# A change to a kernel

A Trainium2 kernel in raw Bass. Each change is traced through the code before it is run; then its result is given, and at the end why.

## The inputs

From the reference program:

~~~python
kernel_name = 'mk_conv_preact_d2_conv_nchw96_4a6551'
~~~

The reference program's inputs, by name, type and shape:

~~~text
x: float32 [32, 96, 128, 128]
L0_conv_w1: float32 [24, 96]
L0_conv_gamma: float32 [24]
L0_conv_beta: float32 [24]
L0_conv_running_mean: float32 [24]
L0_conv_running_var: float32 [24]
L0_conv_w2: float32 [864, 24]
L0_conv_b2: float32 [864]
L0_conv_bias: float32 [96]
L1_conv_diff_metric: float32 [96, 2, 2]
~~~

## The kernel

This version passes the check below. Parts that the changes do not touch are left out, as marked.

~~~python
from contextlib import ExitStack
import math
import concourse.bass as bass
from concourse import mybir
F32 = mybir.dt.float32
F16 = mybir.dt.float16
ALU = mybir.AluOpType
ACT = mybir.ActivationFunctionType
AX = mybir.AxisListType
B, C, H, W = 32, 96, 128, 128
G = 32
GC = C // G
IMG = H * W
RED = C // 4
EPS = 1e-5
QB = 4
QUADS = B // QB
XB = 8
XCHUNKS = B // XB
BANK = 512
K0 = 3
P0 = -(-H // K0)
W0 = P0 * K0
K1 = 9
REACH = K1 // 2
STRIPS = 4
SR = H // STRIPS
TR, TCOL = 16, 8
HALVES = SR // TR
TILES = W // TCOL
OR, OC = TR + K1 - 1, TCOL + K1 - 1
BC = BANK // TR
BANKS = HALVES * W // BC
FILL = 4
FILLS = HALVES * TILES // FILL
NC = BC
NCHUNKS = W // NC
SUBS = SR * W // 512
PADDED = H + 2 * B
LOOP = 6
TURNS = C // LOOP
LEAD = 6
SX = 2.0 ** 8
SW = 2.0 ** 16
ALPHA = 0.65
C1 = 1.0 / math.gamma(1.0 + 1.0 / ALPHA)
C2 = math.sqrt(2.0 * C1)
VAL = 3.0 * (-2.0 + (1.0 + 2.0 * ALPHA) * C2) / ((1.0 + 2.0 * ALPHA) * (-2.0 * C1 + 3.0 * C2))
GAUSS = VAL / (4.0 * math.pi * C1)
POISSON = (1.0 - VAL) * math.gamma(1.5) / math.pi ** 1.5 * C2
CHUNKS = 4
CHUNK = IMG // CHUNKS
BN = 512
STATS = CHUNK // BN
def statistics_block(nc, ctx, t, d, sem):
    def sb(name, shape, dt=F32):
        return ctx.enter_context(nc.sbuf_tensor(name, shape, dt))
# ... lines 58 to 68 left out
    ps = ctx.enter_context(nc.psum_tensor("ps_small", [H, 512], F32))
    pwide = ctx.enter_context(nc.psum_tensor("ps_wide", [H, 2, 512], F32))
# ... lines 71 to 81 left out
    def _(sp):
        for dst, src in ((group_sum, d["group_sum"]), (w1rep, d["w1rep"]), (bnvec, d["bnvec"]),
                         (first_of_group, d["first_of_group"]),
                         *((t[n], d[n]) for n in ("biasb", "dm", "y0", "y1", "mask0", "mask1", "classes",
                                                  "w2rot", "average", "ident"))):
            sp.dma_start(dst[:], src).then_inc(consts_loaded, 16)
        for i in range(CHUNKS):
            sp.dma_start(piece[i][:], d["xs"][0, :, i * CHUNK:(i + 1) * CHUNK]).then_inc(piece_loaded[i], 16)
        with sp.Fori(1, B) as b:
            for i in range(CHUNKS):
                sp.wait_ge(piece_read, CHUNKS * (b - 1) + i + 1)
                sp.dma_start(piece[i][:], d["xs"][bass.ds(b, 1), :, i * CHUNK:(i + 1) * CHUNK]
                             .rearrange("a c n -> (a c) n")).then_inc(piece_loaded[i], 16)
    @block.vector
    def _(dve):
        count = [0]
        def link(ins):
            count[0] += 1
            ins.then_inc(chain, 1)
            dve.wait_ge(chain, count[0])
        with dve.Fori(0, B) as b:
            for i in range(CHUNKS):
                dve.wait_ge(piece_loaded[i], 16 * b + 16)
                for j in range(STATS):
                    ins = dve.bn_stats(bn[:, bass.ds(b, 1), i * STATS + j, :].rearrange("c a s -> c (a s)"),
                                       piece[i][:, j * BN:(j + 1) * BN])
                ins.then_inc(piece_read, 1)
        dve.wait_ge(piece_read, B * CHUNKS)
        for b in range(B):
            ins = dve.bn_aggr(mv[:, b, :], bn[:, b, :, :].rearrange("c n s -> c (n s)"))
        link(ins)
        s = small
        dve.tensor_copy(s["t1"][:], mv[:, :, 0]).then_inc(to_psum, 1)
        dve.wait_ge(psum_ready, 1)
        link(dve.tensor_scalar(s["gmean"][:], ps[0:C, 0:B], 1.0 / GC, None, ALU.mult))
        link(dve.tensor_tensor(s["dev"][:], mv[:, :, 0], s["gmean"][:], ALU.subtract))
        link(dve.tensor_tensor(s["t2"][:], s["dev"][:], s["dev"][:], ALU.mult))
        dve.tensor_tensor(s["var"][:], s["t2"][:], mv[:, :, 1], ALU.add).then_inc(to_psum, 1)
        dve.wait_ge(psum_ready, 2)
        dve.tensor_scalar(s["vare"][:], ps[0:C, B:2 * B], 1.0 / GC, EPS, ALU.mult, ALU.add).then_inc(to_act, 1)
        dve.wait_ge(act_done, 1)
        link(dve.reciprocal(s["rs"][:], s["sd"][:]))
        link(dve.tensor_tensor(s["t1"][:], s["rs"][:], s["rs"][:], ALU.mult))
        link(dve.tensor_tensor(s["t2"][:], s["t1"][:], s["vare"][:], ALU.mult))
        link(dve.tensor_scalar(s["t1"][:], s["t2"][:], -0.5, 1.5, ALU.mult, ALU.add))
        link(dve.tensor_tensor(s["hm"][:], s["rs"][:], s["t1"][:], ALU.mult))
        link(dve.tensor_copy(s["rs"][:], s["hm"][:]))
        dve.tensor_tensor(s["pooled"][:], s["dev"][:], s["rs"][:], ALU.mult).then_inc(to_psum, 1)
        dve.wait_ge(consts_loaded, 16 * 14)
        dve.tensor_scalar(col["rve"][:], bnvec[:, 3:4], EPS, None, ALU.add).then_inc(to_act, 1)
        dve.wait_ge(act_done, 2)
        link(dve.reciprocal(col["rr"][:], col["rsd"][:]))
        link(dve.tensor_tensor(col["c1"][:], col["rr"][:], col["rr"][:], ALU.mult))
        link(dve.tensor_tensor(col["c2"][:], col["c1"][:], col["rve"][:], ALU.mult))
        link(dve.tensor_scalar(col["c1"][:], col["c2"][:], -0.5, 1.5, ALU.mult, ALU.add))
        link(dve.tensor_tensor(col["c2"][:], col["rr"][:], col["c1"][:], ALU.mult))
        link(dve.tensor_tensor(col["bnscale"][:], col["c2"][:], bnvec[:, 0:1], ALU.mult))
        dve.wait_ge(psum_ready, 3)
        dve.tensor_scalar(s["hlin"][:], ps[0:C, 2 * B:3 * B], bnvec[:, 2:3], col["bnscale"][:, 0:1],
                          ALU.subtract, ALU.mult).then_inc(to_act, 1)
        dve.wait_ge(act_done, 3)
        link(dve.tensor_scalar(s["hm"][:], s["hsig"][:], bnvec[:, 4:5], bnvec[:, 5:6], ALU.mult, ALU.add))
        fog = first_of_group[:].unsqueeze(2).broadcast_to([C, G, B])
        dve.tensor_tensor(wide[:], fog, s["gmean"][:].unsqueeze(1).broadcast_to([C, G, B]), ALU.mult).then_inc(to_psum, 1)
        dve.wait_ge(psum_ready, 4)
        pw = pwide[:].rearrange("p a n -> p (a n)")
        link(dve.tensor_scalar(t["negmean"][:], pw, -1.0, None, ALU.mult))
        dve.tensor_tensor(wide[:], fog, s["rs"][:].unsqueeze(1).broadcast_to([C, G, B]), ALU.mult).then_inc(to_psum, 1)
        dve.wait_ge(psum_ready, 5)
        link(dve.tensor_tensor(t["hidden"][:], pw[0:C, :].rearrange("p (g b) -> p g b", b=B),
                               s["hm"][:].unsqueeze(1).broadcast_to([C, G, B]), ALU.mult))
        hid = t["hidden"][:].rearrange("p g b -> p (g b)")
        link(dve.tensor_scalar(hid, hid, bnvec[:, 6:7], None, ALU.add))
    @block.scalar
    def _(act):
        act.wait_ge(to_act, 1)
        nc.scalar.activation(small["sd"][:], small["vare"][:], ACT.Sqrt).then_inc(act_done, 1)
        act.wait_ge(to_act, 2)
        nc.scalar.activation(col["rsd"][:], col["rve"][:], ACT.Sqrt).then_inc(act_done, 1)
        act.wait_ge(to_act, 3)
        nc.scalar.activation(small["hsig"][:], small["hlin"][:], ACT.Sigmoid, bias=bnvec[:, 1:2]).then_inc(act_done, 1)
    @block.gpsimd
    def _(pool):
        nc.gpsimd.memset(ones[:], 1.0).then_inc(ones_set, 1)
    @block.tensor
    def _(pe):
        pe.wait_ge(consts_loaded, 16 * 14)
        pe.wait_ge(ones_set, 1)
        steps = ((group_sum, small["t1"], 0), (group_sum, small["var"], B), (w1rep, small["pooled"], 2 * B))
        for n, (lhs, rhs, at) in enumerate(steps):
            pe.wait_ge(to_psum, n + 1)
            nc.tensor.matmul(ps[0:C, at:at + B], lhs[:], rhs[:], start=True, stop=True).then_inc(psum_ready, 1)
        for n in range(2):
            pe.wait_ge(to_psum, 4 + n)
            for a in range(2):
                ins = nc.tensor.matmul(pwide[:, a, :], ones[:], wide[:].rearrange("c g b -> c (g b)")[:, a * 512:(a + 1) * 512],
                                       start=True, stop=True)
            ins.then_inc(psum_ready, 1)
def main_block(nc, ctx, t, d, sem):
    def sb(name, shape, dt=F32):
        return ctx.enter_context(nc.sbuf_tensor(name, shape, dt))
    xt = [sb(f"xt{k}", [H, XB, W]) for k in range(XCHUNKS)]
    band0 = [sb(f"band0_{i}", [H, QB * K0, W0]) for i in range(2)]
    wmix = [sb(f"wmix{i}", [C, B * K0 * K0]) for i in range(2)]
    wrow = [sb(f"wrow{i}", [H, B * K0 * K0]) for i in range(2)]
    x1row = sb("x1row", [H, B, W])
    strip = [sb(f"strip{j}", [H, SR, W]) for j in range(LOOP)]
    norm = [sb(f"norm{i}", [H, NC // TCOL, SR, TCOL]) for i in range(2)]
    tile_hi = sb("tile_hi", [H, HALVES * TILES, PADDED], F16)
    tile_lo = sb("tile_lo", [H, HALVES * TILES, PADDED], F16)
    taps_hi = [sb(f"taps_hi{i}", [H, OC, OR], F16) for i in range(2)]
    taps_lo = [sb(f"taps_lo{i}", [H, OC, OR], F16) for i in range(2)]
    zr = [sb(f"zr{i}", [H, OR]) for i in range(2)]
    zc = [sb(f"zc{i}", [H, OC]) for i in range(2)]
    za, zb, zd, ze = (sb(n, [H, OC * OR]) for n in ("za", "zb", "zd", "ze"))
    bnp = sb("bnp", [H, GC * SUBS, 6])
    n_sub = GC * SUBS
    dvp = sb("dvp", [H, n_sub, 2])
    sqp = sb("sqp", [H, n_sub, 2])
# ... lines 201 to 204 left out
    def psum(name, shape):
        return ctx.enter_context(nc.psum_tensor(name, shape, F32))
    p0 = [psum(f"p0_{i}", [H, QB, W]) for i in range(2)]
    pt = [psum(f"pt{i}", [H, FILL, H]) for i in range(2)]
    p1 = [psum(f"p1_{i}", [H, BC, TR]) for i in range(2)]
    pw = psum("pw", [H, BANK])
    pst = psum("pst", [H, BANK])
    x_loaded = [sem(f"x_loaded{k}") for k in range(XCHUNKS)]
    centred = sem("centred")
    mixed = sem("mixed")
    taps0_ready = sem("taps0_ready")
    wrow_copied = sem("wrow_copied")
    band0_built = sem("band0_built")
# ... lines 218 to 229 left out
    scale_chain = sem("scale_chain")
    scales_ready = sem("scales_ready")
    norm_done = sem("norm_done")
    turned = sem("turned")
    hi_done = sem("hi_done")
    lo_done = sem("lo_done")
    pads_zero = sem("pads_zero")
    r2_chain = sem("r2_chain")
    r2_ready = sem("r2_ready")
    s_ready = sem("s_ready")
    root_ready = sem("root_ready")
    taps_chain = sem("taps_chain")
    conv1_bank = sem("conv1_bank")
    evac1_done = sem("evac1_done")
    stored = [sem(f"stored{j}") for j in range(LOOP)]
    block = ctx.enter_context(nc.Block())
    def tiles_of(f):
        first = f % HALVES * TILES + f // HALVES * FILL
        return slice(first, first + FILL)
    def banks_over(f):
        return HALVES * min(f // HALVES + 2, W // BC)
    def known(v):
        return isinstance(v, int)
    class Unit:
        def __init__(self, turn, j):
            self.turn, self.j = turn + j // LOOP, j % LOOP
            self.u = LOOP * self.turn + self.j
            self.slot = self.j % 2
            self.c = self.j % GC
            self.group = LOOP // GC * self.turn + self.j // GC
            self.gslot = self.j // GC % 2
            self.real = not known(self.u) or 0 <= self.u < C
    def need(eng, s, value):
        if not known(value) or value > 0:
            eng.wait_ge(s, value)
    def units(eng, step):
        for j in range(-LEAD, LOOP):
            step(j // LOOP, j % LOOP)
        with eng.Fori(1, TURNS - 1) as turn:
            for j in range(LOOP):
                now = eng.alloc_register(f"turn_of_step{j}")
                eng.reg_mov(now, turn)
                step(eng.snap(now, min_val=1, max_val=TURNS - 2), j)
        for j in range(LOOP):
            step(TURNS - 1, j)
    @block.sync
    def _(sp):
        def load(v):
            for k in range(XCHUNKS):
                need(sp, conv0_quad, QUADS * (v.u - 1) + XB // QB * (k + 1))
                src = d["x_rows"][bass.ds(v.u, 1), :, XB * k:XB * (k + 1), :]
                sp.dma_start(xt[k][:], src.rearrange("a h b w -> h (a b) w")).then_inc(x_loaded[k], 16)
        def store(v):
            need(sp, evac1_done, BANKS * (v.u + 1))
            for q in range(STRIPS):
                dst = d["out_strips"][bass.ds(v.u, 1), q, :, :]
                sp.dma_start(dst.rearrange("a b n -> (a b) n"),
                             strip[v.j][B * q:B * (q + 1), :, :].rearrange("p r w -> p (r w)")).then_inc(stored[v.j], 16)
        def step(turn, j):
            a, o = Unit(turn, j), Unit(turn, j + 6)
            if o.real:
                load(o)
            if a.real:
                store(a)
        units(sp, step)
        for s in stored:
            sp.wait_ge(s, 16 * STRIPS * TURNS)
    @block.scalar
    def _(act):
        def centre(v, k):
            need(act, x_loaded[k], 16 * (v.u + 1))
            for b in range(XB):
                ins = nc.scalar.activation(xt[k][:, b, :], xt[k][:, b, :], ACT.Identity,
                                           bias=t["negmean"][:, bass.ds(B * v.group + XB * k + b, 1)])
            ins.then_inc(centred, 1)
        def root(v):
            need(act, vare_ready, v.group + 1)
            nc.scalar.activation(col["sd"][:], col["vare"][:], ACT.Sqrt).then_inc(sd_ready, 1)
        def normalise(v, k):
            need(act, scales_ready, v.group + 1)
            need(act, turned, FILLS * v.u + HALVES * (k - 1))
            nc.scalar.activation(norm[k % 2][:].rearrange("p i r s -> p r i s"),
                                 strip[v.j][:, :, NC * k:NC * (k + 1)].rearrange("p r (i s) -> p r i s", s=TCOL),
                                 ACT.Identity, bias=offset[v.gslot][:, 0:1],
                                 scale=scale[v.gslot][:, 0:1]).then_inc(norm_done, 1)
        def high(v, f):
            need(act, turned, FILLS * v.u + f + 1)
            need(act, conv1_bank, BANKS * (v.u - 1) + banks_over(f))
            nc.scalar.activation(tile_hi[:, tiles_of(f), B:B + H], pt[f % 2][:], ACT.Copy).then_inc(hi_done, 1)
        def tap_parts(v):
            need(act, s_ready, v.u + 1)
            nc.scalar.activation(zb[:], za[:], ACT.Sqrt).then_inc(root_ready, 1)
            need(act, taps_chain, 9 * v.u)
            nc.scalar.activation(ze[:], zd[:], ACT.Exp, scale=-1.0 / (4.0 * C1)).then_inc(root_ready, 1)
        def step(turn, j):
            a, n, w, o = Unit(turn, j), Unit(turn, j + 1), Unit(turn, j + 5), Unit(turn, j + 6)
            if a.real:
                high(a, 4)
                high(a, 5)
            if w.real:
                centre(w, 2)
            if a.real:
                high(a, 6)
                high(a, 7)
            if n.real:
                tap_parts(n)
            if w.real:
                centre(w, 3)
            if n.real:
                if j % GC == GC - 1:
                    root(n)
                normalise(n, 0)
                normalise(n, 1)
                high(n, 0)
                high(n, 1)
            if o.real:
                centre(o, 0)
            if n.real:
                normalise(n, 2)
                high(n, 2)
                high(n, 3)
            if o.real:
                centre(o, 1)
            if n.real:
                normalise(n, 3)
        units(act, step)
    @block.gpsimd
    def _(pool):
        def mix(v):
            need(pool, taps0_ready, v.u - 1)
            shape = [C, B, K0 * K0]
            w2c = t["w2rot"][:, bass.ds(K0 * K0 * v.u, K0 * K0)]
            hid = t["hidden"][:].rearrange("k g b -> k (g b)")[:, bass.ds(B * v.group, B)]
            nc.gpsimd.tensor_tensor(wmix[v.slot][:].rearrange("k (b r) -> k b r", b=B),
                                    w2c.unsqueeze(1).broadcast_to(shape),
                                    hid.unsqueeze(2).broadcast_to(shape), ALU.mult).then_inc(mixed, 1)
        def band(v, q):
            need(pool, wrow_copied, v.u + 1)
            need(pool, conv0_quad, QUADS * v.u + q - 1)
            n = QB * K0
            shape = [H, n, P0, K0]
            taps = wrow[v.slot][:, q * n * K0:(q + 1) * n * K0].rearrange("p (n j) -> p n j", j=K0)
            nc.gpsimd.tensor_tensor(band0[q % 2][:].rearrange("p n (a j) -> p n a j", j=K0),
                                    t["mask0"][:].rearrange("p (a j) -> p a j", j=K0).unsqueeze(1).broadcast_to(shape),
                                    taps.unsqueeze(2).broadcast_to(shape), ALU.mult).then_inc(band0_built, 1)
        def distance(v):
            base = 6 * v.u
            full = [H, OC, OR]
            def entry(i, n):
                return t["dm"][:, bass.ds(4 * v.u + i, 1)].broadcast_to([H, n])
            need(pool, r2_ready, v.u)
            for i in range(2):
                nc.gpsimd.tensor_tensor(zr[i][:], entry(2 * i, OR), t["y0"][:], ALU.mult)
                ins = nc.gpsimd.tensor_tensor(zc[i][:], entry(2 * i + 1, OC), t["y1"][:], ALU.mult)
                ins.then_inc(r2_chain, 1)
            need(pool, taps_chain, 9 * v.u)
            for i, z in enumerate((za, zd)):
                need(pool, r2_chain, base + 2 + i)
                nc.gpsimd.tensor_tensor(z[:].rearrange("p (x y) -> p x y", x=OC), zr[i][:].unsqueeze(1).broadcast_to(full),
                                        zc[i][:].unsqueeze(2).broadcast_to(full), ALU.add).then_inc(r2_chain, 1)
            for i, z in enumerate((za, zd)):
                need(pool, r2_chain, base + 3 + i)
                nc.gpsimd.tensor_tensor(z[:], z[:], z[:], ALU.mult).then_inc(r2_chain, 1)
            need(pool, r2_chain, base + 6)
            nc.gpsimd.tensor_tensor(zd[:], za[:], zd[:], ALU.add).then_inc(r2_ready, 1)
        def step(turn, j):
            n, w, o = Unit(turn, j + 1), Unit(turn, j + 5), Unit(turn, j + 6)
            for q in range(QUADS):
                if w.real:
                    band(w, q)
                if q == 0 and n.real:
                    distance(n)
                if q == 1 and o.real:
                    mix(o)
        units(pool, step)
    @block.vector
    def _(dve):
        def copy_wrow(v):
            need(dve, taps0_ready, v.u + 1)
            need(dve, band0_built, QUADS * (v.u - 1))
            dve.tensor_copy(wrow[v.slot][:], pw[:, 0:B * K0 * K0]).then_inc(wrow_copied, 1)
        def evac0(v, q):
            need(dve, conv0_quad, QUADS * v.u + q + 1)
            if q == 0:
                need(dve, stripped, XCHUNKS * v.u)
            mean = t["negmean"][:, bass.ds(B * v.group + QB * q, QB)].unsqueeze(2).broadcast_to([H, QB, W])
            dve.scalar_tensor_tensor(x1row[:, QB * q:QB * (q + 1), :], p0[q % 2][:], t["biasb"][:, bass.ds(v.u, 1)],
                                     mean, ALU.add, ALU.subtract).then_inc(evac0_done, 1)
        def turn_rows(v, i):
            if i == 0:
                need(dve, evac0_done, QUADS * (v.u + 1))
                need(dve, stored[v.j], 16 * STRIPS * v.turn)
            cols = slice(W // XCHUNKS * i, W // XCHUNKS * (i + 1))
            dve.transpose(strip[v.j][:, :, cols].rearrange("p r w -> p w r"),
                          x1row[:, :, cols].rearrange("p b w -> p w b")).then_inc(stripped, 1)
        def stats(v, i):
            if i == 0:
                need(dve, stripped, XCHUNKS * (v.u + 1))
                if v.c == 0:
                    need(dve, var_local, v.group)
            rows = SR // SUBS
            dve.bn_stats(bnp[:, SUBS * v.c + i, :], strip[v.j][:, rows * i:rows * (i + 1), :]
                         .rearrange("p r w -> p (r w)")).then_inc(bn_done, 1)
        def local_mean(v):
            need(dve, bn_done, SUBS * GC * (v.group + 1))
            need(dve, mean_ready, v.group)
            dve.tensor_reduce(col["msum"][:], bnp[:, :, 1:6:3], AX.XY, ALU.add).then_inc(mean_local, 1)
        def local_var(v):
            base = 3 * v.group
            need(dve, mean_ready, v.group + 1)
            need(dve, scales_ready, v.group)
            dve.tensor_copy(col["gm"][:], pst[:, 0:1]).then_inc(mean_chain, 1)
            need(dve, mean_chain, base + 1)
            dve.tensor_scalar(dvp[:], bnp[:, :, 1:6:3], col["gm"][:, 0:1], None, ALU.subtract).then_inc(mean_chain, 1)
            need(dve, mean_chain, base + 2)
            dve.tensor_tensor(sqp[:], dvp[:], dvp[:], ALU.mult).then_inc(mean_chain, 1)
            need(dve, mean_chain, base + 3)
            dve.scalar_tensor_tensor(vap[:], bnp[:, :, 2:6:3], 2.0 / BANK, sqp[:], ALU.mult, ALU.add).then_inc(var_sum, 1)
            need(dve, var_sum, v.group + 1)
            dve.tensor_reduce(col["vsum"][:], vap[:], AX.XY, ALU.add).then_inc(var_local, 1)
        def scales(v, part):
            base = 5 * v.group
            if part == 0:
                need(dve, var_ready, v.group + 1)
                dve.tensor_scalar(col["vare"][:], pst[:, 1:2], EPS, None, ALU.add).then_inc(vare_ready, 1)
                return
            need(dve, vare_ready, v.group + 1)
            need(dve, sd_ready, v.group + 1)
            dve.reciprocal(col["rs"][:], col["sd"][:]).then_inc(scale_chain, 1)
            need(dve, scale_chain, base + 1)
            dve.tensor_tensor(col["s1"][:], col["rs"][:], col["rs"][:], ALU.mult).then_inc(scale_chain, 1)
            need(dve, scale_chain, base + 2)
            dve.tensor_tensor(col["s2"][:], col["s1"][:], col["vare"][:], ALU.mult).then_inc(scale_chain, 1)
            need(dve, scale_chain, base + 3)
            dve.tensor_scalar(col["s3"][:], col["s2"][:], -0.5 * SX, 1.5 * SX, ALU.mult, ALU.add).then_inc(scale_chain, 1)
            need(dve, scale_chain, base + 4)
            need(dve, norm_done, NCHUNKS * GC * (v.group - 1))
            dve.tensor_tensor(scale[v.gslot][:], col["rs"][:], col["s3"][:], ALU.mult).then_inc(scale_chain, 1)
            need(dve, scale_chain, base + 5)
            dve.scalar_tensor_tensor(offset[v.gslot][:], col["gm"][:], -1.0, scale[v.gslot][:], ALU.mult,
                                     ALU.mult).then_inc(scales_ready, 1)
        def low(v, f):
            need(dve, hi_done, FILLS * v.u + f + 1)
            need(dve, conv1_bank, BANKS * (v.u - 1) + banks_over(f))
            dve.tensor_tensor(tile_lo[:, tiles_of(f), B:B + H], pt[f % 2][:], tile_hi[:, tiles_of(f), B:B + H],
                              ALU.subtract).then_inc(lo_done, 1)
        def tap_sum(v):
            need(dve, r2_ready, v.u + 1)
            dve.tensor_scalar(za[:], zd[:], C2 * C2, None, ALU.add).then_inc(s_ready, 1)
        def taps1(v, first, last):
            base = 9 * v.u
            taps_h = taps_hi[v.slot][:].rearrange("p x y -> p (x y)")
            taps_l = taps_lo[v.slot][:].rearrange("p x y -> p (x y)")
            steps = (
                lambda: dve.reciprocal(zd[:], zb[:]),
                lambda: dve.tensor_tensor(zd[:], zd[:], za[:], ALU.mult),
                lambda: dve.tensor_tensor(zb[:], zb[:], zd[:], ALU.add),
                lambda: dve.tensor_tensor(zb[:], zb[:], za[:], ALU.mult),
                lambda: dve.reciprocal(zd[:], zb[:]),
                lambda: dve.scalar_tensor_tensor(ze[:], ze[:], GAUSS / (2.0 * POISSON), zd[:], ALU.mult, ALU.add),
                lambda: dve.scalar_tensor_tensor(zb[:], ze[:], 2.0 * POISSON * SW, t["mask1"][:], ALU.mult, ALU.mult),
                lambda: dve.tensor_copy(taps_h, zb[:]),
                lambda: dve.tensor_tensor(taps_l, zb[:], taps_h, ALU.subtract),
            )
            for k in range(first, last):
                if k == 0:
                    need(dve, root_ready, 2 * v.u + 2)
                need(dve, taps_chain, base + k)
                steps[k]().then_inc(taps_chain, 1)
        def evac1(v, i):
            need(dve, conv1_bank, BANKS * v.u + i + 1)
            w, h = divmod(i, HALVES)
            part = strip[v.j][:, TR * h:TR * (h + 1), BC * w:BC * (w + 1)]
            dve.scalar_tensor_tensor(part, p1[i % 2][:].rearrange("p c r -> p r c"), 1.0 / (SX * SW), part,
                                     ALU.mult, ALU.add).then_inc(evac1_done, 1)
        for z in (tile_hi, tile_lo):
            dve.memset(z[:, :, 0:B], 0.0)
            ins = dve.memset(z[:, :, B + H:PADDED], 0.0)
        ins.then_inc(pads_zero, 1)
        stats_by = (0, 0, 0, 2, 4, 5, 6, 7, 8)
        taps1_by = (0, 0, 0, 1, 4, 5, 7, 9, 9)
        def step(turn, j):
            a, n, m = Unit(turn, j), Unit(turn, j + 1), Unit(turn, j + 4)
            w, o = Unit(turn, j + 5), Unit(turn, j + 6)
            scaling = j % GC == GC - 1 and n.real
            if scaling:
                local_mean(n)
            if a.real:
                low(a, 4)
                low(a, 5)
            if m.real:
                turn_rows(m, 0)
                turn_rows(m, 1)
            if a.real:
                evac1(a, 0)
            if m.real:
                turn_rows(m, 2)
                turn_rows(m, 3)
            for i in range(BANKS):
                if i == 1 and a.real:
                    low(a, 6)
                    low(a, 7)
                if i == 1 and n.real:
                    tap_sum(n)
                if i == 3 and scaling:
                    scales(n, 1)
                if i > 0 and a.real:
                    evac1(a, i)
                if w.real:
                    evac0(w, i)
                if i == 0 and scaling:
                    local_var(n)
                if i == 2 and scaling:
                    scales(n, 0)
                if i == 4 and n.real:
                    low(n, 0)
                    low(n, 1)
                if i == 5 and o.real:
                    copy_wrow(o)
                if i == 6 and n.real:
                    low(n, 2)
                    low(n, 3)
                if m.real:
                    for k in range(stats_by[i], stats_by[i + 1]):
                        stats(m, k)
                if n.real:
                    taps1(n, taps1_by[i], taps1_by[i + 1])
        units(dve, step)
    @block.tensor
    def _(pe):
        def taps0(v):
            need(pe, mixed, v.u + 1)
            need(pe, wrow_copied, v.u)
            nc.tensor.matmul(pw[:, 0:B * K0 * K0], t["classes"][:], wmix[v.slot][:], start=True, stop=True).then_inc(taps0_ready, 1)
        def conv0(v, q):
            need(pe, centred, XCHUNKS * v.u + q // 2 + 1)
            need(pe, band0_built, QUADS * v.u + q + 1)
            need(pe, evac0_done, QUADS * v.u + q - 1)
            for b in range(QB):
                image = xt[QB * q // XB][:, (QB * q + b) % XB, :]
                for k, dx in enumerate((1, 0, 2)):
                    a, e = max(0, 1 - dx), W - max(0, dx - 1)
                    ins = nc.tensor.matmul(p0[q % 2][:, b, a:e], band0[q % 2][:, b * K0 + dx, 0:H],
                                           image[:, a + dx - 1:e + dx - 1], start=k == 0, stop=k == 2)
            ins.then_inc(conv0_quad, 1)
        def turn(v, f):
            need(pe, norm_done, NCHUNKS * v.u + f // 2 + 1)
            need(pe, lo_done, FILLS * v.u + f - 1)
            for i in range(FILL):
                tile = norm[f // 2 % 2][:, i, TR * (f % 2):TR * (f % 2 + 1), :].rearrange("p r s -> p (r s)")
                ins = nc.tensor.transpose(pt[f % 2][:, i, :], tile, t["ident"][:])
            ins.then_inc(turned, 1)
        def conv1(v, i):
            need(pe, evac1_done, BANKS * v.u + i - 1)
            w, h = divmod(i, HALVES)
            fills = FILLS * v.u + min(HALVES * (w + 2), FILLS)
            need(pe, hi_done, fills)
            need(pe, lo_done, fills)
            need(pe, taps_chain, 9 * (v.u + 1))
            out = p1[i % 2]
            sources = ((h, 0, 0, TR, REACH), (1 - h, h - 1, 0, REACH, OR - REACH), (1 - h, h, TR - REACH, TR, 0))
            left = BC * w
            whole = range(left // TCOL, (left + BC) // TCOL)
            tiles = [k for k in (*whole, whole[0] - 1, whole[-1] + 1) if 0 <= k < TILES]
            work = []
            for k in tiles:
                a = max(left, TCOL * k - REACH)
                e = min(left + BC, TCOL * k + TCOL + REACH)
                s = a - (TCOL * k - REACH)
                for half, shift, r0, r1, tap in sources:
                    data = slice(B + B * shift, B + B * shift + H)
                    dst = out[:, a - left:e - left, r0:r1]
                    hi, lo = (z[:, half * TILES + k, data] for z in (tile_hi, tile_lo))
                    th, tl = (z[v.slot][:, s:s + e - a, tap:tap + r1 - r0] for z in (taps_hi, taps_lo))
                    work += [(dst, hi, th), (dst, hi, tl), (dst, lo, th)]
            for n, (dst, data, taps) in enumerate(work):
                ins = nc.tensor.matmul(dst, data, taps, start=n == 0, stop=n == len(work) - 1, skip_group_check=True)
            ins.then_inc(conv1_bank, 1)
        def mean(v):
            need(pe, mean_local, v.group + 1)
            nc.tensor.matmul(pst[:, 0:1], t["average"][:], col["msum"][:], start=True, stop=True).then_inc(mean_ready, 1)
        def var(v):
            need(pe, var_local, v.group + 1)
            nc.tensor.matmul(pst[:, 1:2], t["average"][:], col["vsum"][:], start=True, stop=True).then_inc(var_ready, 1)
        pe.wait_ge(pads_zero, 1)
        def step(turn_, j):
            a, n, w, o = Unit(turn_, j), Unit(turn_, j + 1), Unit(turn_, j + 5), Unit(turn_, j + 6)
            scaling = j % GC == GC - 1 and n.real
            if a.real:
                turn(a, 4)
                turn(a, 5)
            for i in range(BANKS):
                if a.real:
                    conv1(a, i)
                if i == 0 and scaling:
                    mean(n)
                if w.real:
                    conv0(w, i)
                if i == 1 and scaling:
                    var(n)
                if i == 0 and a.real:
                    turn(a, 6)
                    turn(a, 7)
                if i == 4 and o.real:
                    taps0(o)
                if i in (4, 6) and n.real:
                    turn(n, i - 4)
                    turn(n, i - 3)
        units(pe, step)
def build(nc, d):
    with ExitStack() as ctx:
        def sem(name):
            return ctx.enter_context(nc.semaphore(name))
        def sb(name, shape, dt=F32):
            return ctx.enter_context(nc.sbuf_tensor(name, shape, dt))
# ... lines 645 to 653 left out
            "classes": sb("classes", [C, H]),
# ... lines 655 to 686 left out
def kernel(x, L0_conv_w1, L0_conv_gamma, L0_conv_beta, L0_conv_running_mean, L0_conv_running_var,
# ... lines 688 to 720 left out
    d = {n: nc.dram_tensor(f"in_{n}_dram", a.shape, mybir.dt.from_np(a.dtype), kind="ExternalInput").ap()
         for n, a in arrays.items()}
    d["out"] = nc.dram_tensor("out_0_dram", (B, C, H, W), F32, kind="ExternalOutput").ap()
# ... lines 724 to 727 left out
~~~

## The check

Each version is built for the chip and then run in the instruction-level simulator with its race detector on. The run must end, and the outputs must be finite and agree with the reference within bounds. A version can fail by a data race, a semaphore race, a deadlock, NaN or inf, wrong values, a read of memory that it has not written, or a refusal by the build. The simulator fills memory that was never written with NaN and refuses most reads of bytes that still belong to an earlier tile.

## Change 1, to the kernel above

~~~diff
--- before.py
+++ after.py
@@ -33,10 +33,13 @@
 BANKS = HALVES * W // BC
 FILL = 4
 FILLS = HALVES * TILES // FILL
-NC = BC
-NCHUNKS = W // NC
+EDGE = REACH * TCOL
+PARTS = 3
+ACT_EDGES = (("bottom", 0), ("bottom", 1), ("top", 0))
+DVE_EDGES = (("top", 1), ("top", 2))
+POOL_EDGES = (("bottom", 2),)
+TAPS_STEPS = 9 + 2 * PARTS
 SUBS = SR * W // 512
-PADDED = H + 2 * B
 LOOP = 6
 TURNS = C // LOOP
 LEAD = 6
@@ -182,13 +185,15 @@
         return ctx.enter_context(nc.sbuf_tensor(name, shape, dt))
     xt = [sb(f"xt{k}", [H, XB, W]) for k in range(XCHUNKS)]
     band0 = [sb(f"band0_{i}", [H, QB * K0, W0]) for i in range(2)]
-    wmix = [sb(f"wmix{i}", [C, B * K0 * K0]) for i in range(2)]
+    wmix = sb("wmix", [C, B * K0 * K0])
     wrow = [sb(f"wrow{i}", [H, B * K0 * K0]) for i in range(2)]
     x1row = sb("x1row", [H, B, W])
     strip = [sb(f"strip{j}", [H, SR, W]) for j in range(LOOP)]
-    norm = [sb(f"norm{i}", [H, NC // TCOL, SR, TCOL]) for i in range(2)]
-    tile_hi = sb("tile_hi", [H, HALVES * TILES, PADDED], F16)
-    tile_lo = sb("tile_lo", [H, HALVES * TILES, PADDED], F16)
+    norm = [sb(f"norm{i}", [H, FILL, TR, TCOL]) for i in range(2)]
+    tile_hi = sb("tile_hi", [H, HALVES * TILES, H], F16)
+    tile_lo = sb("tile_lo", [H, HALVES * TILES, H], F16)
+    halo = {e: sb(f"halo_{e}", [PARTS * EDGE, HALVES * TILES, H], F16) for e in ("bottom", "top")}
+    taps_halo = [{e: sb(f"taps_{e}{i}", [PARTS * EDGE, OC, REACH], F16) for e in ("bottom", "top")} for i in range(2)]
     taps_hi = [sb(f"taps_hi{i}", [H, OC, OR], F16) for i in range(2)]
     taps_lo = [sb(f"taps_lo{i}", [H, OC, OR], F16) for i in range(2)]
     zr = [sb(f"zr{i}", [H, OR]) for i in range(2)]
@@ -233,6 +238,9 @@
     turned = sem("turned")
     hi_done = sem("hi_done")
     lo_done = sem("lo_done")
+    halo_act = sem("halo_act")
+    halo_dve = sem("halo_dve")
+    halo_pool = sem("halo_pool")
     pads_zero = sem("pads_zero")
     r2_chain = sem("r2_chain")
     r2_ready = sem("r2_ready")
@@ -246,6 +254,18 @@
     def tiles_of(f):
         first = f % HALVES * TILES + f // HALVES * FILL
         return slice(first, first + FILL)
+    EDGE_PIXELS = {"bottom": slice(H - EDGE, H), "top": slice(0, EDGE)}
+    EDGE_ROWS = {"bottom": slice(OR - REACH, OR), "top": slice(0, REACH)}
+    def halo_copy(f, edge, part):
+        half, other = f % HALVES, 1 - f % HALVES
+        src = (tile_hi, tile_hi, tile_lo)[part][EDGE_PIXELS[edge], tiles_of(f), :]
+        first = other * TILES + f // HALVES * FILL
+        dst = halo[edge][EDGE * part:EDGE * (part + 1), first:first + FILL, :]
+        if edge == "bottom" and half == HALVES - 1:
+            return dst[:, :, B:H], src[:, :, 0:H - B]
+        if edge == "top" and half == 0:
+            return dst[:, :, 0:H - B], src[:, :, B:H]
+        return dst, src
     def banks_over(f):
         return HALVES * min(f // HALVES + 2, W // BC)
     def known(v):
@@ -307,30 +327,46 @@
             nc.scalar.activation(col["sd"][:], col["vare"][:], ACT.Sqrt).then_inc(sd_ready, 1)
         def normalise(v, k):
             need(act, scales_ready, v.group + 1)
-            need(act, turned, FILLS * v.u + HALVES * (k - 1))
+            need(act, turned, FILLS * v.u + k - 1)
+            w, h = divmod(k, HALVES)
             nc.scalar.activation(norm[k % 2][:].rearrange("p i r s -> p r i s"),
-                                 strip[v.j][:, :, NC * k:NC * (k + 1)].rearrange("p r (i s) -> p r i s", s=TCOL),
+                                 strip[v.j][:, TR * h:TR * (h + 1), BC * w:BC * (w + 1)]
+                                 .rearrange("p r (i s) -> p r i s", s=TCOL),
                                  ACT.Identity, bias=offset[v.gslot][:, 0:1],
                                  scale=scale[v.gslot][:, 0:1]).then_inc(norm_done, 1)
         def high(v, f):
             need(act, turned, FILLS * v.u + f + 1)
             need(act, conv1_bank, BANKS * (v.u - 1) + banks_over(f))
-            nc.scalar.activation(tile_hi[:, tiles_of(f), B:B + H], pt[f % 2][:], ACT.Copy).then_inc(hi_done, 1)
+            nc.scalar.activation(tile_hi[:, tiles_of(f), :], pt[f % 2][:], ACT.Copy).then_inc(hi_done, 1)
+        def edges(v, f):
+            need(act, hi_done, FILLS * v.u + f + 1)
+            for edge, part in ACT_EDGES:
+                dst, src = halo_copy(f, edge, part)
+                ins = nc.scalar.activation(dst, src, ACT.Copy)
+            ins.then_inc(halo_act, 1)
         def tap_parts(v):
             need(act, s_ready, v.u + 1)
             nc.scalar.activation(zb[:], za[:], ACT.Sqrt).then_inc(root_ready, 1)
-            need(act, taps_chain, 9 * v.u)
+            need(act, taps_chain, TAPS_STEPS * v.u)
             nc.scalar.activation(ze[:], zd[:], ACT.Exp, scale=-1.0 / (4.0 * C1)).then_inc(root_ready, 1)
+        def pair(v, f, following):
+            for k in (f, f + 1):
+                high(v, k)
+                if following.real:
+                    normalise(following, (k + 2) % FILLS)
+            for k in (f, f + 1):
+                edges(v, k)
         def step(turn, j):
             a, n, w, o = Unit(turn, j), Unit(turn, j + 1), Unit(turn, j + 5), Unit(turn, j + 6)
             if a.real:
-                high(a, 4)
-                high(a, 5)
+                pair(a, 4, a)
             if w.real:
                 centre(w, 2)
             if a.real:
-                high(a, 6)
-                high(a, 7)
+                for k in (6, 7):
+                    high(a, k)
+                for k in (6, 7):
+                    edges(a, k)
             if n.real:
                 tap_parts(n)
             if w.real:
@@ -340,27 +376,22 @@
                     root(n)
                 normalise(n, 0)
                 normalise(n, 1)
-                high(n, 0)
-                high(n, 1)
+                pair(n, 0, n)
             if o.real:
                 centre(o, 0)
             if n.real:
-                normalise(n, 2)
-                high(n, 2)
-                high(n, 3)
+                pair(n, 2, n)
             if o.real:
                 centre(o, 1)
-            if n.real:
-                normalise(n, 3)
         units(act, step)
     @block.gpsimd
     def _(pool):
         def mix(v):
-            need(pool, taps0_ready, v.u - 1)
+            need(pool, taps0_ready, v.u)
             shape = [C, B, K0 * K0]
             w2c = t["w2rot"][:, bass.ds(K0 * K0 * v.u, K0 * K0)]
             hid = t["hidden"][:].rearrange("k g b -> k (g b)")[:, bass.ds(B * v.group, B)]
-            nc.gpsimd.tensor_tensor(wmix[v.slot][:].rearrange("k (b r) -> k b r", b=B),
+            nc.gpsimd.tensor_tensor(wmix[:].rearrange("k (b r) -> k b r", b=B),
                                     w2c.unsqueeze(1).broadcast_to(shape),
                                     hid.unsqueeze(2).broadcast_to(shape), ALU.mult).then_inc(mixed, 1)
         def band(v, q):
@@ -372,6 +403,13 @@
             nc.gpsimd.tensor_tensor(band0[q % 2][:].rearrange("p n (a j) -> p n a j", j=K0),
                                     t["mask0"][:].rearrange("p (a j) -> p a j", j=K0).unsqueeze(1).broadcast_to(shape),
                                     taps.unsqueeze(2).broadcast_to(shape), ALU.mult).then_inc(band0_built, 1)
+        def edges(v, f):
+            need(pool, lo_done, FILLS * v.u + f + 1)
+            need(pool, conv1_bank, BANKS * (v.u - 1) + banks_over(f))
+            for edge, part in POOL_EDGES:
+                dst, src = halo_copy(f, edge, part)
+                ins = nc.gpsimd.tensor_tensor(dst, src, src, ALU.max)
+            ins.then_inc(halo_pool, 1)
         def distance(v):
             base = 6 * v.u
             full = [H, OC, OR]
@@ -382,7 +420,7 @@
                 nc.gpsimd.tensor_tensor(zr[i][:], entry(2 * i, OR), t["y0"][:], ALU.mult)
                 ins = nc.gpsimd.tensor_tensor(zc[i][:], entry(2 * i + 1, OC), t["y1"][:], ALU.mult)
                 ins.then_inc(r2_chain, 1)
-            need(pool, taps_chain, 9 * v.u)
+            need(pool, taps_chain, TAPS_STEPS * v.u)
             for i, z in enumerate((za, zd)):
                 need(pool, r2_chain, base + 2 + i)
                 nc.gpsimd.tensor_tensor(z[:].rearrange("p (x y) -> p x y", x=OC), zr[i][:].unsqueeze(1).broadcast_to(full),
@@ -393,10 +431,22 @@
             need(pool, r2_chain, base + 6)
             nc.gpsimd.tensor_tensor(zd[:], za[:], zd[:], ALU.add).then_inc(r2_ready, 1)
         def step(turn, j):
-            n, w, o = Unit(turn, j + 1), Unit(turn, j + 5), Unit(turn, j + 6)
+            a, n, w, o = Unit(turn, j), Unit(turn, j + 1), Unit(turn, j + 5), Unit(turn, j + 6)
             for q in range(QUADS):
                 if w.real:
                     band(w, q)
+                if q == 2 and a.real:
+                    edges(a, 4)
+                    edges(a, 5)
+                if q == 3 and a.real:
+                    edges(a, 6)
+                    edges(a, 7)
+                if q == 6 and n.real:
+                    edges(n, 0)
+                    edges(n, 1)
+                if q == 7 and n.real:
+                    edges(n, 2)
+                    edges(n, 3)
                 if q == 0 and n.real:
                     distance(n)
                 if q == 1 and o.real:
@@ -463,7 +513,7 @@
             need(dve, scale_chain, base + 3)
             dve.tensor_scalar(col["s3"][:], col["s2"][:], -0.5 * SX, 1.5 * SX, ALU.mult, ALU.add).then_inc(scale_chain, 1)
             need(dve, scale_chain, base + 4)
-            need(dve, norm_done, NCHUNKS * GC * (v.group - 1))
+            need(dve, norm_done, FILLS * GC * (v.group - 1))
             dve.tensor_tensor(scale[v.gslot][:], col["rs"][:], col["s3"][:], ALU.mult).then_inc(scale_chain, 1)
             need(dve, scale_chain, base + 5)
             dve.scalar_tensor_tensor(offset[v.gslot][:], col["gm"][:], -1.0, scale[v.gslot][:], ALU.mult,
@@ -471,13 +521,19 @@
         def low(v, f):
             need(dve, hi_done, FILLS * v.u + f + 1)
             need(dve, conv1_bank, BANKS * (v.u - 1) + banks_over(f))
-            dve.tensor_tensor(tile_lo[:, tiles_of(f), B:B + H], pt[f % 2][:], tile_hi[:, tiles_of(f), B:B + H],
+            dve.tensor_tensor(tile_lo[:, tiles_of(f), :], pt[f % 2][:], tile_hi[:, tiles_of(f), :],
                               ALU.subtract).then_inc(lo_done, 1)
+        def edges(v, f):
+            need(dve, lo_done, FILLS * v.u + f + 1)
+            for edge, part in DVE_EDGES:
+                dst, src = halo_copy(f, edge, part)
+                ins = dve.tensor_copy(dst, src)
+            ins.then_inc(halo_dve, 1)
         def tap_sum(v):
             need(dve, r2_ready, v.u + 1)
             dve.tensor_scalar(za[:], zd[:], C2 * C2, None, ALU.add).then_inc(s_ready, 1)
         def taps1(v, first, last):
-            base = 9 * v.u
+            base = TAPS_STEPS * v.u
             taps_h = taps_hi[v.slot][:].rearrange("p x y -> p (x y)")
             taps_l = taps_lo[v.slot][:].rearrange("p x y -> p (x y)")
             steps = (
@@ -490,6 +546,10 @@
                 lambda: dve.scalar_tensor_tensor(zb[:], ze[:], 2.0 * POISSON * SW, t["mask1"][:], ALU.mult, ALU.mult),
                 lambda: dve.tensor_copy(taps_h, zb[:]),
                 lambda: dve.tensor_tensor(taps_l, zb[:], taps_h, ALU.subtract),
+                *(lambda edge=edge, part=part, whole=whole: dve.tensor_copy(
+                    taps_halo[v.slot][edge][EDGE * part:EDGE * (part + 1), :, :],
+                    whole[v.slot][EDGE_PIXELS[edge], :, EDGE_ROWS[edge]])
+                  for edge in ("bottom", "top") for part, whole in enumerate((taps_hi, taps_lo, taps_hi))),
             )
             for k in range(first, last):
                 if k == 0:
@@ -502,12 +562,10 @@
             part = strip[v.j][:, TR * h:TR * (h + 1), BC * w:BC * (w + 1)]
             dve.scalar_tensor_tensor(part, p1[i % 2][:].rearrange("p c r -> p r c"), 1.0 / (SX * SW), part,
                                      ALU.mult, ALU.add).then_inc(evac1_done, 1)
-        for z in (tile_hi, tile_lo):
-            dve.memset(z[:, :, 0:B], 0.0)
-            ins = dve.memset(z[:, :, B + H:PADDED], 0.0)
-        ins.then_inc(pads_zero, 1)
+        dve.memset(halo["bottom"][:, 0:TILES, 0:B], 0.0)
+        dve.memset(halo["top"][:, TILES:HALVES * TILES, H - B:H], 0.0).then_inc(pads_zero, 1)
         stats_by = (0, 0, 0, 2, 4, 5, 6, 7, 8)
-        taps1_by = (0, 0, 0, 1, 4, 5, 7, 9, 9)
+        taps1_by = (0, 0, 0, 1, 4, 5, 8, 11, TAPS_STEPS)
         def step(turn, j):
             a, n, m = Unit(turn, j), Unit(turn, j + 1), Unit(turn, j + 4)
             w, o = Unit(turn, j + 5), Unit(turn, j + 6)
@@ -517,6 +575,8 @@
             if a.real:
                 low(a, 4)
                 low(a, 5)
+                edges(a, 4)
+                edges(a, 5)
             if m.real:
                 turn_rows(m, 0)
                 turn_rows(m, 1)
@@ -529,6 +589,8 @@
                 if i == 1 and a.real:
                     low(a, 6)
                     low(a, 7)
+                    edges(a, 6)
+                    edges(a, 7)
                 if i == 1 and n.real:
                     tap_sum(n)
                 if i == 3 and scaling:
@@ -544,11 +606,15 @@
                 if i == 4 and n.real:
                     low(n, 0)
                     low(n, 1)
+                    edges(n, 0)
+                    edges(n, 1)
                 if i == 5 and o.real:
                     copy_wrow(o)
                 if i == 6 and n.real:
                     low(n, 2)
                     low(n, 3)
+                    edges(n, 2)
+                    edges(n, 3)
                 if m.real:
                     for k in range(stats_by[i], stats_by[i + 1]):
                         stats(m, k)
@@ -560,7 +626,7 @@
         def taps0(v):
             need(pe, mixed, v.u + 1)
             need(pe, wrow_copied, v.u)
-            nc.tensor.matmul(pw[:, 0:B * K0 * K0], t["classes"][:], wmix[v.slot][:], start=True, stop=True).then_inc(taps0_ready, 1)
+            nc.tensor.matmul(pw[:, 0:B * K0 * K0], t["classes"][:], wmix[:], start=True, stop=True).then_inc(taps0_ready, 1)
         def conv0(v, q):
             need(pe, centred, XCHUNKS * v.u + q // 2 + 1)
             need(pe, band0_built, QUADS * v.u + q + 1)
@@ -573,21 +639,20 @@
                                            image[:, a + dx - 1:e + dx - 1], start=k == 0, stop=k == 2)
             ins.then_inc(conv0_quad, 1)
         def turn(v, f):
-            need(pe, norm_done, NCHUNKS * v.u + f // 2 + 1)
+            need(pe, norm_done, FILLS * v.u + f + 1)
             need(pe, lo_done, FILLS * v.u + f - 1)
             for i in range(FILL):
-                tile = norm[f // 2 % 2][:, i, TR * (f % 2):TR * (f % 2 + 1), :].rearrange("p r s -> p (r s)")
+                tile = norm[f % 2][:, i, :, :].rearrange("p r s -> p (r s)")
                 ins = nc.tensor.transpose(pt[f % 2][:, i, :], tile, t["ident"][:])
             ins.then_inc(turned, 1)
         def conv1(v, i):
             need(pe, evac1_done, BANKS * v.u + i - 1)
             w, h = divmod(i, HALVES)
             fills = FILLS * v.u + min(HALVES * (w + 2), FILLS)
-            need(pe, hi_done, fills)
-            need(pe, lo_done, fills)
-            need(pe, taps_chain, 9 * (v.u + 1))
+            for done in (hi_done, lo_done, halo_act, halo_dve, halo_pool):
+                need(pe, done, fills)
+            need(pe, taps_chain, TAPS_STEPS * (v.u + 1))
             out = p1[i % 2]
-            sources = ((h, 0, 0, TR, REACH), (1 - h, h - 1, 0, REACH, OR - REACH), (1 - h, h, TR - REACH, TR, 0))
             left = BC * w
             whole = range(left // TCOL, (left + BC) // TCOL)
             tiles = [k for k in (*whole, whole[0] - 1, whole[-1] + 1) if 0 <= k < TILES]
@@ -595,13 +660,13 @@
             for k in tiles:
                 a = max(left, TCOL * k - REACH)
                 e = min(left + BC, TCOL * k + TCOL + REACH)
-                s = a - (TCOL * k - REACH)
-                for half, shift, r0, r1, tap in sources:
-                    data = slice(B + B * shift, B + B * shift + H)
-                    dst = out[:, a - left:e - left, r0:r1]
-                    hi, lo = (z[:, half * TILES + k, data] for z in (tile_hi, tile_lo))
-                    th, tl = (z[v.slot][:, s:s + e - a, tap:tap + r1 - r0] for z in (taps_hi, taps_lo))
-                    work += [(dst, hi, th), (dst, hi, tl), (dst, lo, th)]
+                dst = out[:, a - left:e - left, :]
+                s = slice(a - (TCOL * k - REACH), e - (TCOL * k - REACH))
+                hi, lo = (z[:, h * TILES + k, :] for z in (tile_hi, tile_lo))
+                th, tl = (z[v.slot][:, s, REACH:REACH + TR] for z in (taps_hi, taps_lo))
+                work += [(dst, hi, th), (dst, hi, tl), (dst, lo, th)]
+                for edge, rows in (("bottom", slice(0, REACH)), ("top", slice(TR - REACH, TR))):
+                    work.append((dst[:, :, rows], halo[edge][:, h * TILES + k, :], taps_halo[v.slot][edge][:, s, :]))
             for n, (dst, data, taps) in enumerate(work):
                 ins = nc.tensor.matmul(dst, data, taps, start=n == 0, stop=n == len(work) - 1, skip_group_check=True)
             ins.then_inc(conv1_bank, 1)
~~~

### Trace

**Step 1. The diff, hunk by hunk.**
1. Constants: `NC`, `NCHUNKS`, `PADDED` go. `EDGE`=4·8=32, `PARTS`=3, `TAPS_STEPS`=15 and the three `*_EDGES` lists arrive.
2. Buffers: `wmix` becomes single, `norm` is [H,4,16,8], the tiles are unpadded, and `halo` [96,32,128] F16 ×2 and `taps_halo` [96,16,4] F16 ×4 are new.
3. Semaphores `halo_act`, `halo_dve`, `halo_pool`.
4. `halo_copy` maps a fill and edge to (dst, src).
5. ACT: `normalise` has k=0..7, `edges` and `pair` are new, and the step order changes.
6. Pool: `mix` waits `taps0_ready` ≥ u; `edges` sits at q=2,3,6,7.
7. DVE: `edges`, six more tap steps, memsets of the halo pads.
8. PE: `turn` per fill, and `conv1` with halo matmuls of K=96.

**Step 2. Constants.** QUADS=8, BC=32, BANKS=8, TILES=16, FILLS=8. So q reaches 7, and every `q ==` branch on Pool is taken.

**Step 3. Halo geometry.** Pixel = r·8+s, so rows 12..15 are pixels 96..127 and rows 0..3 are 0..31. The old source (1-h, h-1) fed output rows 0:4 with taps 20:24, which is "bottom" with `EDGE_ROWS` 20:24. The old (1-h, h) is "top" with taps 0:4. A tap at row index 20 or above needs source row ≥12, so 32 pixels suffice given REACH 4; mask1's contents are unseen, but the shapes imply this band.

Strip shift: half 1's bottom goes to half 0 of the next strip, `dst[:, :, B:H], src[:, :, 0:H - B]`, matching the old slice start B+B·(-1)=0. Half 0's top goes to half 1 of the previous strip with the opposite shift. Both agree. Products: halo parts (hi,hi,lo) against taps (hi,lo,hi) give hi·hi, hi·lo, lo·hi, the same three as before.

**Step 4. Is every halo byte written before a read?** Half 0's bottom lacks 0:B, and `halo["bottom"][:, 0:TILES, 0:B]` covers it. Half 1's top lacks 96:128, and the second memset covers that. PE waits `pads_zero` 1, carried by the later memset on an in-order DVE queue. Part owners: bottom 0,1 and top 0 on ACT; top 1,2 on DVE; bottom 2 on Pool. All six exist. `taps_halo` gets six copies at k=9..14, and PE waits 15·(u+1). Nothing is left unwritten.

**Step 5. Counts in conv1.** Bank w reads tiles 4w-1..4w+4, so fill groups up to w+1 in both halves, `fills`=8u+min(2(w+2),8). Each halo semaphore gains one per fill. The order on ACT is 0,1,2,3 (as n), then 4,5,6,7 (as a); DVE and Pool are the same. Only the last of three ACT copies increments; the Trainium skill states that the ScalarE queue is strict FIFO.

**Step 6. Write after read on the halo.** Could unit v's copies overwrite what `conv1` of v-1 still reads? Group g is read by banks of w=g-1..g+1, and `banks_over`=2·min(g+2,4) covers them. ACT's `high` and DVE's `low` take that wait just before `edges`; Pool takes it itself. For the source side, `high(v+1,f)` waits for a bank that itself waited on `halo_*` ≥ 8u+min(2(g+3),8) > 8u+f. That orders DVE's and Pool's reads of the tiles ahead of the rewrite.

**Step 7. Read after write of sources.** ACT `edges` waits its own `hi_done` 8u+f+1. DVE `edges` waits `lo_done`, with `hi_done` already met in `low`. Pool waits `lo_done` and reads only tile_lo.

**Step 8. norm ring.** `normalise(v,k)` waits `turned` ≥ 8u+k-1, so turn k-2, the last reader of slot k%2, has finished. k=0 at u=1 waits 7, which covers turn 6 of unit 0. The order is 0,1, then 2,3 within pair 0, 4,5 within pair 2, and 6,7 in the next step: ascending.

Fills 6 and 7 now read `strip` in step a, while `evac1` writes it in place. `evac1(a,0)` touches rows 0:16, cols 0:32; `normalise(a,7)` reads rows 16:32, cols 96:128, so they are disjoint. `evac1(a,1)` follows `low(a,7)`, whose `hi_done` implies turn 7 and norm 7. `scale` has two slots and waits `FILLS * GC * (group-1)`=24(g-1), the new count.

**Step 9. wmix with one slot.** `mix(o)` at q=1 waits `taps0_ready` ≥ o.u, so the matmul of o-1, issued at i=4 one step earlier, is done. `taps0(o)` follows this mix. No cycle.

**Step 10. Deadlock, middle step.** Does Pool stall a bank that it must feed? `conv1(a,2)` needs `halo_pool` 8u+6 from q=2; `band(w,2)` before it needs `conv0(w,0)`, which PE issues at i=0. `conv1(a,4)` needs 8u+8 from q=3; `band(w,3)` needs `conv0(w,1)`, at i=1. `edges(a,6)` needs DVE `low` at i=1, then `hi` 6, then turn 6 at PE i=0.

`edges(n,0)` at q=6 stands before `band(w,7)`; it needs turn(n,0) at PE i=4 and bank 4 of a, both before `conv0(w,7)`. `edges(n,2)` follows `band(w,7)` and needs turns at i=6.

On ACT, `high(a,5)` needs turn 5, whose norm 5 was issued a step earlier. `high(n,1)` needs norm 1. `high(n,2)` needs norm 2 and `lo_done` 8n+1. `tap_parts(n)` precedes `root`, and DVE's k=0 step runs at i=2. Nothing closes a cycle.

**Step 11. Ends.** For u=0, `banks_over`-8 ≤ 0 is skipped by `need`. In the last step n is unreal and pair(a,4,a) still emits norms 6 and 7.

**Step 12. taps_halo reuse.** Its slot was last read by `conv1` of u-2, whose `evac1` DVE has already waited on. Steps are chained by `base + k`; `taps1_by` ends at 15.

**Step 13. Operands.** Partition starts are 0, 32, 64, 96 with 32 partitions. The DVE copies have one SBUF input. Pool reads 96..127 twice and writes 64..95; the Trainium skill does not say that such an offset is refused. K=96 at partition 0 is what `wmix` already uses. The halo matmuls follow the full-row matmul of the same columns in one bank, so they accumulate; `start` stays at n==0.

**Step 14. Space in bytes.** Growth: halo 16384 + taps_halo 512 − wmix 1152 − norm 4096 − tiles 8192 = +3456. The printed `main_block` sum is 194784. Constants inferred from use: negmean 4096, hidden 4096, w2rot 3456, dm and mask1 1536 each, the rest about 2.6 KB, giving about 17316. With `vap` and small columns the total is about 212.3 to 212.8 KB against about 208 KiB (about 212,800 bytes). Some declarations are left out, so the total cannot be closed; what is visible fits narrowly.

**Step 15. Weighing.** No ordering or value fault was found. The riskiest new access is Pool's halo write, closed by `need(pool, conv1_bank, ...)` and conv1's wait on `halo_pool`. The remaining risk is the narrow SBUF space and the Pool partition offset. The forecast is a pass.

Verdict before the run: it passes the check (chance of passing: 82 in 100).

### Result

The version was refused by the build.

~~~text
AssertionError: tensor_tensor on nc.gpsimd: max with in0 dt.float16, in1 dt.float16 and out dt.float16 has no Pool-engine datapath: with a floating-point out the Pool engine runs only pow, or add, subtract and mult on floating-point inputs (neuron-cc: NCC_IBIR766 "the Pool engine only supports pow/add/subtract/mult for float TensorTensor", or NCC_IXCG966 / NCC_IXCG083 when in0 is a 32- or 64-bit integer); use nc.vector.tensor_tensor
  line 454, in _: units(pool, step)
  line 287, in units: step(j // LOOP, j % LOOP)
  line 445, in step: edges(n, 0)
  line 411, in edges: ins = nc.gpsimd.tensor_tensor(dst, src, src, ALU.max)
~~~

## Trying a fix

The message says that `tensor_tensor` on `nc.gpsimd` has no Pool datapath for `max` with in0, in1 and out all float16: with a floating-point output only pow, add, subtract and mult run there. Change 1 added `edges` to the Pool block, where `nc.gpsimd.tensor_tensor(dst, src, src, ALU.max)` uses the maximum of a value with itself as a copy. `tile_lo` and `halo` are both F16. The first emitted case is `edges(n, 0)`, so every later Pool edge is refused too. The other Pool `tensor_tensor` calls use mult or add. The repair must move the bytes unchanged with a permitted Pool operation. `nc.gpsimd.tensor_copy` does this with one input, keeps the work on Pool and keeps `halo_pool` with its waits. Moving it to DVE would abandon the split.

~~~diff
--- before.py
+++ after.py
@@ -409,5 +409,5 @@
             for edge, part in POOL_EDGES:
                 dst, src = halo_copy(f, edge, part)
-                ins = nc.gpsimd.tensor_tensor(dst, src, src, ALU.max)
+                ins = nc.gpsimd.tensor_copy(dst, src)
             ins.then_inc(halo_pool, 1)
         def distance(v):
~~~

The copy writes the same float16 values to the same 32 partitions, after the same waits on `lo_done` and `conv1_bank`, and still gives `halo_pool` one increment per fill. No buffer or count changes. The refusal came after the SBUF declarations in `main_block`, which makes a space failure less likely. What remains is that Pool may object to reading from partition 96 and writing at 64, or that the run shows a hidden order or value fault. A pass is likely. Chance of passing: 84 in 100.

The patched version failed with a data race.

~~~text
RaceCondition: Serialization hazard (Pool instruction with Q7 core 6 reading SBUF partitions 96-111 then Pool instruction with Q7 core 0 reading SBUF partitions 96-111): the earlier instruction is Pool instruction #60 and engine Pool is only synchronized with Pool instructions through #58 when the current instruction issues; two Q7 cores both reading, or both writing, the same 16 SBUF partitions at the same time can corrupt data and hang the Pool engine (seen on trn2 hardware). Make the Pool engine wait for the earlier instruction's completion before it issues the current one.
Earlier instruction:
I-4933 :  PL TensorTensor wait:S[conv0_quad]>=37 out=[dt.float32@band0_0_set:[[1548, 128], [1, 1548]]] in=[dt.float32@mask0_set:[[129, 128], [0, 12], [1, 129]], dt.float32@wrow0_set+216:[[288, 128], [3, 12], [0, 43], [1, 3]]] op=AluOpType.mult  update:S[band0_built]++1
Current instruction:
[cut]
~~~

### A second try, on top of the first

The first fault is gone: the build accepts `tensor_copy`. A race that it hid now shows. The earlier instruction waits `conv0_quad` ≥ 37 = 8·4+6-1 and reads `wrow0` from 216 = 6·36, so it is `band(w, 6)` of unit 4. It spans 128 partitions, so core 6 reads 96-111. The current instruction is cut; by order it is `edges(n, 0)` of unit 0, whose source starts at 96, so its core 0 reads 96-111. Neither `lo_done` nor `conv1_bank` waits for that band. The destination at 64 has the same slip against writes, and so have later full-width instructions. The setting line is `POOL_EDGES`. A repair needs waits on both sides or operands at partition 0. Only ("top", 0) has both there, so Pool takes it and DVE, already behind `lo_done`, takes ("bottom", 2).

~~~diff
--- before.py
+++ after.py
@@ -36,7 +36,7 @@
 EDGE = REACH * TCOL
 PARTS = 3
-ACT_EDGES = (("bottom", 0), ("bottom", 1), ("top", 0))
-DVE_EDGES = (("top", 1), ("top", 2))
-POOL_EDGES = (("bottom", 2),)
+ACT_EDGES = (("bottom", 0), ("bottom", 1))
+DVE_EDGES = (("top", 1), ("top", 2), ("bottom", 2))
+POOL_EDGES = (("top", 0),)
 TAPS_STEPS = 9 + 2 * PARTS
 SUBS = SR * W // 512
~~~

Pool now reads `tile_hi` 0-31 and writes `halo` 0-31, each partition with the core that serves it in every other Pool instruction. `lo_done` comes after `hi_done`, so that source is ready, and `conv1_bank` guards the destination. DVE reads `tile_lo` after its own wait. All six parts keep one owner, each halo semaphore still gains one per fill, and no wait or space total changes. What remains is a value or order fault deeper in the run, so a pass is likely. Chance of passing: 86 in 100.

The patched version passed the check.

The run confirms, though not on a chip, that `tensor_copy` with the new owners cures both faults and adds no wait. It keeps the three-engine split but gives Pool a `tile_hi` part and DVE a third copy. The `tensor_copy` hunk was run alone and left the race; the new owners were not run without it. The second try's "A repair needs waits on both sides or operands at partition 0" is too strict: giving the part to another engine would also remove the hazard.

## Why change 1 failed

The deciding rule comes from the first message: a floating-point `tensor_tensor` on Pool may only be pow, add, subtract or mult. Before the change, the printed calls in `mix`, `band` and `distance` kept to mult and add.

The build stopped there and hid a second fault. In a Pool compute instruction the Q7 cores are counted from the start partition of the operand. The Trainium skill's GPSIMD page states that consecutive Pool instructions are no barrier between those cores. An operand that starts elsewhere therefore hands 16 partitions to a different core than the neighbouring full-width instruction does, and both cores may be on them at once. Waits on ACT, DVE or PE work do not help unless they also cover the earlier Pool instruction. Before the change, `mix`, `band` and `distance` took all their SBUF operands from partition 0, so each core stayed on its own partitions.

On a chip. The build refuses this version, so no program exists and nothing reaches a chip.

The trace in hindsight. Step 13 went wrong twice. It looked at partition starts but never at the operation and dtype of `nc.gpsimd.tensor_tensor(dst, src, src, ALU.max)`. Every other printed Pool `tensor_tensor` uses `ALU.mult` or `ALU.add` and writes an F32 tile, so max into F16 was new there.

It also saw the offset from 96..127 to 64..95 and asked only whether it would be refused. The question to ask was which core takes those partitions, and which core of the Pool instruction before or after does. Steps 6 and 7 ordered the Pool copy against other engines, not against Pool itself, so step 15's "No ordering or value fault was found" was false. It named the Pool write as riskiest, and closed it with waits that leave `band` unordered.

Step 14's figures recount: growth 3456 bytes and a printed sum of 194784. Its total leaned on inferred sizes. The patched version has the same buffers, so its run settles that they fit.

To carry over. When a change adds an instruction on the Pool engine, check its ALU op together with its operand dtypes: a floating-point `tensor_tensor` with any op but pow, add, subtract or mult is refused, as `ALU.max`, used there as a copy, was. Then compare the start partition of each SBUF operand with those of the Pool instructions around it. Where they differ and the partition ranges overlap, two Q7 cores can meet on the same 16 partitions. Then, if both instructions read or both write those partitions, Pool needs a wait for its own earlier instruction or an explicit drain, or the operands have to start alike, or another engine has to take the work.
